# A change to a kernel

A Trainium2 kernel in raw Bass for eight cores. Each change is traced through the code before it is run; then its result is given, and at the end why.

## The inputs

From the reference program:

~~~python
kernel_name = 'mk_prb_d1_jaxref_1024_c22093'
def setup_inputs(seed: int = 0):
    np.random.seed(seed)
    _w = jnp.asarray
    def _L0_attn_setup():
        import jax, jax.numpy as jnp
        import numpy as np
        BSZ, T, DM, N = (8, 4096, 1024, 64)
        LN_EPS = 1e-05
        key = jax.random.key(seed)
        ks = jax.random.split(key, 7)
        return {'x': jax.random.normal(ks[0], (BSZ, T, DM), jnp.float32), 'log_A': jax.random.normal(ks[1], (DM, N), jnp.float32) * 0.01 - 4.0, 'B_param': jax.random.normal(ks[2], (DM, N), jnp.float32) * 0.01, 'C_param': jax.random.normal(ks[3], (DM, N), jnp.float32) * 0.01, 'D_param': jnp.ones((DM,), jnp.float32), 'log_dt': jax.random.normal(ks[4], (DM,), jnp.float32) * 0.01 - 4.0, 'ln_gamma': jnp.ones((DM,), jnp.float32), 'ln_beta': jnp.zeros((DM,), jnp.float32), 'W_out': jax.random.normal(ks[5], (DM, DM), jnp.float32) / np.sqrt(DM).astype(np.float32), 'b_out': jnp.zeros((DM,), jnp.float32)}
    _L0_attn_in = _L0_attn_setup()
    def _L0_ffn_setup():
        import jax, jax.numpy as jnp
        import numpy as np
        EMB = 1024
        FF = 4 * EMB
        def _ternary(w):
            scale = jnp.maximum(jnp.mean(jnp.abs(w)), 1e-08)
            w_t = jnp.clip(jnp.round(w / scale), -1.0, 1.0)
            return w + jax.lax.stop_gradient(w_t - w)
        key = jax.random.key(seed)
        kx, k1, k2, kb1, kb2 = jax.random.split(key, 5)
        x = jax.random.normal(kx, (4, 2048, EMB), dtype=jnp.float32)
        lim1 = 1.0 / np.sqrt(EMB)
        lim2 = 1.0 / np.sqrt(FF)
        W1 = jax.random.uniform(k1, (FF, EMB), jnp.float32, -lim1, lim1)
        b1 = jax.random.uniform(kb1, (FF,), jnp.float32, -lim1, lim1)
        W2 = jax.random.uniform(k2, (EMB, FF), jnp.float32, -lim2, lim2)
        b2 = jax.random.uniform(kb2, (EMB,), jnp.float32, -lim2, lim2)
        return {'x': x, 'W1': W1, 'b1': b1, 'W2': W2, 'b2': b2}
    _L0_ffn_in = _L0_ffn_setup()
    _d = {
        "L0_attn_x": _L0_attn_in["x"],
        "L0_attn_log_A": _L0_attn_in["log_A"],
        "L0_attn_B_param": _L0_attn_in["B_param"],
        "L0_attn_C_param": _L0_attn_in["C_param"],
        "L0_attn_D_param": _L0_attn_in["D_param"],
        "L0_attn_log_dt": _L0_attn_in["log_dt"],
        "L0_attn_ln_gamma": _L0_attn_in["ln_gamma"],
        "L0_attn_ln_beta": _L0_attn_in["ln_beta"],
        "L0_attn_W_out": _L0_attn_in["W_out"],
        "L0_attn_b_out": _L0_attn_in["b_out"],
        "L0_ffn_W1": _L0_ffn_in["W1"],
        "L0_ffn_b1": _L0_ffn_in["b1"],
        "L0_ffn_W2": _L0_ffn_in["W2"],
        "L0_ffn_b2": _L0_ffn_in["b2"],
    }
    _x0 = _d["L0_attn_x"]
    _d["L0_attn_x"] = jax.random.normal(jax.random.fold_in(jax.random.key(seed), 1), (8, 2048, 1024), dtype=_x0.dtype)
    del _x0
    return _d
~~~

## The kernel

This version passes the check below.

~~~python
import math
import numpy as np
from contextlib import ExitStack
import concourse.bass as bass
import concourse.mybir as mybir
from concourse.bass_utils import run_bass_kernel_spmd
F32 = mybir.dt.float32
BF16 = mybir.dt.bfloat16
FP8 = mybir.dt.float8e4
U8 = mybir.dt.uint8
U32 = mybir.dt.uint32
AF = mybir.ActivationFunctionType
ALU = mybir.AluOpType
AX = mybir.AxisListType
T, D, NS, L, M, FF = 2048, 1024, 64, 128, 16, 4096
NU = 4
KX = 5
NKX = KX + 1
PAIRS = [(k, j) for k in range(NKX) for j in range(k + 1)]
NR = len(PAIRS)
NV = NR + NKX + 1
RW = 64
LAM0 = math.exp(-8.0)
TSn = 2048.0
EPS = 1e-5
NB, BT, NF, NP = 4, 512, 32, 16
ONE8, MINUS8 = 56.0, 184.0
NRES = 7
W1_ORDER = [7, 8, 9, 0, 10, 11, 1, 12, 13, 2, 14, 3, 4, 15, 5, 6]
W1_RANK = {p: i for i, p in enumerate(W1_ORDER)}
STREAM_SLOT = {7: 2, 8: 1, 9: 0, 10: 2, 11: 1, 12: 0, 13: 1, 14: 0, 15: 0}
STREAM_PREV = {10: 7, 11: 8, 12: 9, 13: 11, 14: 12, 15: 14}
STREAM_USE = {p: sum(1 for q in STREAM_SLOT if q < p and STREAM_SLOT[q] == STREAM_SLOT[p])
              for p in STREAM_SLOT}
NMR = 2 * NKX
CW = (NKX + 1) * NMR
RWID = 3 * 512 + 3 * 128
K_ORDER = [NU] + list(range(NU))
BC_ORDER = [NU] + list(range(NU))
CUTS = [slice(0, 512), slice(512, 1024)]
LAST_CUTS = [slice(0, 512), slice(512, 768), slice(768, 1024)]
W2_ORDER = list(range(3, NP)) + [0, 1, 2]
def _host_constants():
    c = {}
    ii = np.arange(L, dtype=np.float64)
    dif = ii[None, :] - ii[:, None]
    mask = dif >= 0
    cP = np.zeros((128, (NU + 1) * 128), dtype=np.float64)
    for k in range(NU):
        cP[:, k * 128:(k + 1) * 128] = np.where(
            mask, np.exp(-LAM0 * np.maximum(dif, 0)) *
            (np.maximum(dif, 0) / TSn) ** k / math.factorial(k), 0.0)
    cP[:, NU * 128:] = np.eye(128)
    c["cP"] = cP.astype(np.float32)
    cQ = np.zeros((128, M * NR))
    cWE = np.zeros((NV, M * 128))
    for cc in range(M):
        tt = cc * 128 + ii
        for r, (k, j) in enumerate(PAIRS):
            cQ[:, cc * NR + r] = np.exp(LAM0 * tt) * (-tt / TSn) ** j / math.factorial(j)
            cWE[r, cc * 128:(cc + 1) * 128] = \
                np.exp(-LAM0 * tt) * (tt / TSn) ** (k - j) / math.factorial(k - j)
    rr = np.arange(T, dtype=np.float64)
    for k in range(NKX):
        cWE[NR + k, :] = np.cumsum(np.exp(-LAM0 * rr) * (rr / TSn) ** k / math.factorial(k))
    cWE[NR + NKX, :] = 1.0
    c["cQ"] = cQ.astype(np.float32)
    c["cWE"] = cWE.astype(np.float32)
    cC = np.zeros((128, CW))
    for hf in range(2):
        for k in range(NKX):
            cC[64 * hf:64 * hf + 64, k * NMR + 2 * k + hf] = 1.0
    cC[0:NMR, NKX * NMR:] = np.eye(NMR)
    cS = np.zeros((2 * NU, 2 * NU * 128))
    for r in range(2 * NU):
        cS[r, r * 128:(r + 1) * 128] = 1.0
    c["cS"] = cS.astype(np.float32)
    c["cC"] = cC.astype(np.float32)
    c["cID"] = np.eye(128, dtype=np.float32)
    return c
def build_nc():
    nc = bass.Bass("TRN2", target_bir_lowering=False)
    def din(name, shape):
        return nc.dram_tensor(name, shape, F32, kind="ExternalInput")
    x_in = din("x", [T, D])
    abc_in = din("abc", [128, 3 * 512])
    rows_in = din("rows", [2, RWID])
    par_in = din("par", [128, NF + 24])
    wo_in = din("wo", [4, 128, 2048])
    bout = din("bout", [D])
    w1_in = din("w1", [NP, 128, 2048])
    w2_in = din("w2", [NP, 128, 2048])
    b2 = din("b2", [D])
    cP_in = din("cP", [128, (NU + 1) * 128])
    cQ_in = din("cQ", [128, M * NR])
    cWE_in = din("cWE", [NV, M * 128])
    cC_in = din("cC", [128, CW])
    cS_in = din("cS", [2 * NU, 2 * NU * 128])
    cID_in = din("cID", [128, 128])
    out_t = nc.dram_tensor("out", [T, D], F32, kind="ExternalOutput")
    scr_yw = nc.dram_tensor("scr_yw", [T, D], F32)
    scr_t = nc.dram_tensor("scr_t", [128, 1], F32)
    cur = [16512]
    def place(size):
        at = cur[0]
        cur[0] = at + (size + 31) // 32 * 32
        assert cur[0] <= 229344, cur[0]
        return at
    def at(name, cols, dt, offset):
        return nc.alloc_sbuf_tensor_at(name, [128, cols], dt, offset=offset)
    a_W1Q = place(32768)
    a_W2Q = place(32768)
    a_H0 = place(32768)
    a_H1 = place(32768)
    a_H2 = place(32768)
    a_XT = place(32768)
    a_R = place(8192)
    a_MB = place(4096)
    a_ID = place(256)
    w1q8 = at("w1q8", NF * 1024, FP8, a_W1Q)
    w1qu = w1q8[:, :].bitcast(U8)
    w1qw = w1q8[:, :].bitcast(U32)
    w2q8 = at("w2q8", NF * 1024, FP8, a_W2Q)
    w2qu = w2q8[:, :].bitcast(U8)
    w2qw = w2q8[:, :].bitcast(U32)
    h = [at("h0", NF * BT, BF16, a_H0), at("h1", NF * BT, BF16, a_H1),
         at("h2", NF * BT, BF16, a_H2), at("h3", NF * BT, BF16, a_W1Q)]
    xT = at("xT", M * 1024, BF16, a_XT)
    res1 = [at(f"res1_{i}", 2048, F32, a_W1Q + 8192 * (i + 1)) for i in range(3)]
    kr = [at(f"kr{i}", 2048, F32, a_W2Q + 8192 * i) for i in range(4)]
    rw = [at("rwA", 2048, F32, a_W1Q), at("rwB", 2048, F32, a_XT + 24576),
          at("rwC", 2048, F32, a_XT + 16384)]
    g2 = [at(f"g2_{i}", 2048, F32, (a_H2 if i < 4 else a_H1) + 8192 * (i % 4))
          for i in range(8)]
    p2 = [at("p2_0", 2048, F32, a_XT), at("p2_1", 2048, F32, a_R),
          at("p2_2", 2048, F32, a_XT + 8192)]
    u = [[at(f"u{i}_{k}", D, BF16, a_H0 + 10240 * i + 2048 * k) for k in range(NU + 1)]
         for i in range(2)]
    xn = [at(f"xn{i}", D, BF16, a_H0 + 20480 + 2048 * i) for i in range(4)]
    yT = [at(f"yT{i}", D, BF16, a_H0 + 28672 + 2048 * i) for i in range(2)]
    woT = at("woT", 8 * 1024, BF16, a_H1)
    gm = [at(f"gm{k}", D, BF16, a_H1 + 16384 + 2048 * k) for k in range(NU + 1)]
    VTs = [at(f"VTs{i}", 512, BF16, a_H1 + 26624 + 1024 * i) for i in range(2)]
    Va = [at(f"Va{i}", 8 * RW, BF16, a_H1 + 28672 + 1024 * i) for i in range(2)]
    S = at("S", 8 * NR, F32, a_H1 + 30720)
    mst = at("mst", 8 * NR, F32, a_H1 + 31392)
    cQs = [at(f"cQsb{i}", NR, BF16, a_H1 + 32064 + 64 * i) for i in range(2)]
    gx = [at(f"gx{i}", 1024, F32, a_H2 + 4096 * i) for i in range(4)]
    yws = [at(f"yws{i}", D, F32, a_H2 + 16384 + 4096 * i) for i in range(2)]
    PF = at("PF", (NU + 1) * 128, F32, a_H2 + 28672)
    wv = [at("wv0", M * 128, BF16, a_H2 + 24576), at("wv1", M * 128, BF16, a_R)]
    PP = [at(f"PP{i}", (NU + 1) * 128, BF16, a_R + 4096 + 1280 * i) for i in range(2)]
    cQ = at("cQs", M * NR, F32, a_R + 6656)
    lA = at("lA_s", 512, F32, a_W2Q)
    lBC = at("lBC_s", 1024, F32, a_W2Q + 2048)
    lB, lC = lBC[:, 0:512], lBC[:, 512:1024]
    dte = at("dte", 512, F32, a_W2Q + 6144)
    lG = at("lG", 512, F32, a_W2Q + 8192)
    mrow = at("mrow", 512, F32, a_W2Q + 10240)
    rD = at("rD", 512, BF16, a_XT + 4096)
    selb = at("selb", 256, BF16, a_XT + 5120)
    wk = [at(f"wk{k}", 512, F32, a_W2Q + 12288 + 2048 * k) for k in range(NKX)]
    sel8 = at("sel8", 2 * NU * 128, BF16, a_W2Q + 24576)
    mrg = at("mrg", 512, BF16, a_W2Q + 26624)
    gh = at("gh", 512, F32, a_XT + 2048)
    rows = at("rows", RWID, F32, a_XT + 6144)
    cC = at("cCs", CW, F32, a_XT + 14336)
    xr = [at(f"xr{i}", D, F32, a_XT + 8192 * i) for i in range(2)]
    yr = [at(f"yr{i}", D, F32, a_XT + 4096 + 8192 * i) for i in range(2)]
    bo_bc = at("bo_bc", D, F32, a_XT + 16384)
    b2_bc = at("b2_bc", D, F32, a_XT + 20480)
    osb = [at(f"osb{i}", D, F32, a_XT + 24576 + 4096 * i) for i in range(2)]
    mb = [at(f"mb{i}", 2048, U8, a_MB + 2048 * i) for i in range(2)]
    mbw = [mb[i][:, :].bitcast(U32) for i in range(2)]
    junk = at("junk", 2048, BF16, a_MB)
    cID = at("cIDb", 128, BF16, a_ID)
    def small(name, cols, dt=F32):
        return at(name, cols, dt, place(cols * (2 if dt == BF16 else 4)))
    cst = small("cst", 4)
    bns = small("bns", M * 12)
    mv = small("mv", 2 * M)
    sd = small("sd", M)
    rstd = small("rstd", M)
    vt1 = small("vt1", M)
    y2 = small("y2", M)
    sd2 = small("sd2", M)
    rstd2 = small("rstd2", M)
    sa = small("sa", M)
    sb = small("sb", M)
    par = small("pars", NF + 24)
    b1s = par[:, 0:NF]
    gam8, bet8, D8 = (par[:, NF + 8 * i:NF + 8 * i + 8] for i in range(3))
    ab1 = small("ab1", NP)
    ab2 = small("ab2", NP)
    tot = small("tot", 4)
    thr = small("thr", 8)
    onesf = small("onesf", 128)
    dump = small("dump", 2)
    tb = small("tb", 128)
    nc.const_aps.register(F32, 0.0, cst[:, 0:1])
    nc.const_aps.register(F32, 1.0, cst[:, 1:2])
    pX = nc.alloc_psum_tensor("pX", [128, 1024], F32)
    pQ = nc.alloc_psum_tensor("pQ", [128, 1024], F32)
    pY = nc.alloc_psum_tensor("pY", [128, 1024], F32)
    pW = nc.alloc_psum_tensor("pW", [128, 1024], F32)
    ptile = [pQ, pY, pW, pX]
    pA = [t_[:, hf * 512:(hf + 1) * 512] for t_ in ptile for hf in range(2)]
    pO = [pX if i == M - 1 else pW for i in range(M)]
    xbank = [pX[:, 0:512].bitcast(BF16), pX[:, 512:1024].bitcast(BF16)]
    vbank = pQ[:, 512:1024].bitcast(BF16)
    st = ExitStack()
    def sem(name):
        return st.enter_context(nc.semaphore(name))
    def out_psum(e, n, cs):
        return ptile[0][:, 0:256] if n == 2 else ptile[e % 4][:, cs]
    def bc_row(t, off, n=128, width=D):
        return bass.AP(t, off, [[0, n], [1, width]])
    with st:
        d_rows = sem("d_rows")
        d_cC = sem("d_cC")
        d_lA = sem("d_lA")
        d_abc = sem("d_abc")
        d_x = [sem(f"d_x{i}") for i in range(4)]
        d_xl = [sem(f"d_xl{i}") for i in range(4)]
        d_par = sem("d_par")
        d_tab = sem("d_tab")
        d_cid = sem("d_cid")
        d_we = sem("d_we")
        d_wo = [sem(f"d_wo{i}") for i in range(2)]
        d_res1 = [sem(f"d_res1_{i}") for i in range(3)]
        d_kr = [sem(f"d_kr{i}") for i in range(4)]
        d_rw = [sem(f"d_rw{i}") for i in range(3)]
        d_g2 = [sem(f"d_g2_{i}") for i in range(8)]
        d_p2 = [sem(f"d_p2_{i}") for i in range(3)]
        d_yw = [sem(f"d_yw{i}") for i in range(2)]
        d_tot = sem("d_tot")
        d_tb = sem("d_tb")
        d_bias = sem("d_bias")
        d_xr = [sem(f"d_xr{i}") for i in range(2)]
        d_yr = [sem(f"d_yr{i}") for i in range(2)]
        d_out = [sem(f"d_out{i}") for i in range(2)]
        s_cst = sem("s_cst")
        s_zero = sem("s_zero")
        s_row = sem("s_row")
        s_exp = sem("s_exp")
        s_w = sem("s_w")
        s_rD = sem("s_rD")
        d_gh = sem("d_gh")
        d_sel = sem("d_sel")
        s_mrg = sem("s_mrg")
        s_bc = sem("s_bc")
        s_gm = sem("s_gm")
        s_mrow = sem("s_mrow")
        s_mev = sem("s_mev")
        s_mom = sem("s_mom")
        s_var = sem("s_var")
        s_sq1 = sem("s_sq1")
        s_rs = sem("s_rs")
        s_sq2 = sem("s_sq2")
        s_xn = sem("s_xn")
        s_T = sem("s_T")
        s_xTev = sem("s_xTev")
        s_u = sem("s_u")
        s_Q = sem("s_Q")
        s_S = sem("s_S")
        s_vm = sem("s_vm")
        s_vtr = sem("s_vtr")
        s_vt = sem("s_vt")
        s_ssm = sem("s_ssm")
        s_yTev = sem("s_yTev")
        s_wout = sem("s_wout")
        s_yWev = sem("s_yWev")
        s_ab1 = sem("s_ab1")
        s_ab2 = sem("s_ab2")
        s_tot1 = sem("s_tot1")
        s_tot2 = sem("s_tot2")
        s_sc = sem("s_sc")
        s_q1 = sem("s_q1")
        s_q2 = sem("s_q2")
        s_mm1 = sem("s_mm1")
        s_gelu = sem("s_gelu")
        s_mm2 = sem("s_mm2")
        s_ep = sem("s_ep")
        with nc.Block() as blk:
            @blk.sync
            def _(sy):
                sy.dma_start(rows[0:2, :], rows_in.ap()).then_inc(d_rows, 16)
                sy.dma_start(lA[:, :], abc_in.ap()[:, 0:512]).then_inc(d_lA, 16)
                sy.dma_start(lBC[:, :], abc_in.ap()[:, 512:1536]).then_inc(d_abc, 16)
                sy.wait_ge(d_lA, 16)
                for c in range(4):
                    sy.dma_start(gx[c][:, :],
                                 x_in.ap()[c * 128:(c + 1) * 128, :]).then_inc(d_x[c], 16)
                def load_x(c):
                    sy.wait_ge(s_xn, c - 3)
                    sy.dma_start(gx[c % 4][:, :],
                                 x_in.ap()[c * 128:(c + 1) * 128, :]).then_inc(d_xl[c % 4], 16)
                def load_w1_sum(p):
                    src = w1_in.ap()[p, :, :]
                    if p < 3:
                        sy.dma_start(res1[p][:, :], src).then_inc(d_res1[p], 16)
                    elif p < NRES:
                        if p == 3:
                            sy.wait_ge(s_mom, 1)
                            sy.wait_ge(s_bc, NU + 1)
                        sy.dma_start(kr[p - 3][:, :], src).then_inc(d_kr[p - 3], 16)
                    else:
                        sl = STREAM_SLOT[p]
                        if p in STREAM_PREV:
                            sy.wait_ge(s_ab1, W1_RANK[STREAM_PREV[p]] + 1)
                        sy.dma_start(rw[sl][:, :], src).then_inc(d_rw[sl], 16)
                load_x(4)
                load_x(5)
                sy.wait_ge(d_wo[0], 32)
                for n in range(NP):
                    load_w1_sum(W1_ORDER[n])
                    if n + 6 < M:
                        load_x(n + 6)
                def load_w1_again(n):
                    if n == 0:
                        sy.wait_ge(s_xn, 14)
                    elif n == 1:
                        sy.wait_ge(s_xn, 16)
                    elif n == 2:
                        sy.wait_ge(d_yw[0], 16 * 8)
                        sy.wait_ge(d_yw[1], 16 * 8)
                    elif n == 3:
                        sy.wait_ge(s_ssm, M)
                    elif n < 8:
                        sy.wait_ge(s_wout, M)
                    else:
                        sy.wait_ge(s_q1, NRES + 1)
                    sy.dma_start(g2[n % 8][:, :],
                                 w1_in.ap()[NRES + n, :, :]).then_inc(d_g2[n % 8], 16)
                def load_w2_sum(i):
                    if i < 4:
                        sy.wait_ge(s_q1, 3 + i + 1)
                    else:
                        sy.wait_ge(s_ab2, i - 3)
                    sy.dma_start(kr[i % 4][:, :],
                                 w2_in.ap()[W2_ORDER[i], :, :]).then_inc(d_kr[i % 4], 16)
                def load_w2(n):
                    if n == 0:
                        sy.wait_ge(s_mm1, NF)
                    elif n == 1:
                        sy.wait_ge(s_ssm, M)
                    elif n == 2:
                        sy.wait_ge(s_mm1, 2 * NF)
                    else:
                        sy.wait_ge(s_q2, n + 1)
                    sy.dma_start(p2[n % 3][:, :], w2_in.ap()[3 + n, :, :]).then_inc(d_p2[n % 3], 16)
                for n in (0, 1, 3, 4, 2, 5, 6, 7, 8):
                    load_w1_again(n)
                for i in range(NP):
                    load_w2_sum(i)
                load_w2(0)
                load_w2(1)
                sy.wait_ge(s_tot2, 1)
                sy.dma_start(scr_t.ap(), tot[:, 1:2]).then_inc(d_tot, 16)
                sy.wait_ge(d_tot, 16)
                sy.dma_start(tb[:, :], bc_row(scr_t, 0, 128, 128)).then_inc(d_tb, 16)
                for n in range(2, NP - 3):
                    load_w2(n)
                sy.wait_ge(s_mm1, 3 * NF)
                sy.dma_start(bo_bc[:, :], bc_row(bout, 0)).then_inc(d_bias, 16)
                sy.dma_start(b2_bc[:, :], bc_row(b2, 0)).then_inc(d_bias, 16)
                def load_xy(e):
                    sl = slice(e * 128, (e + 1) * 128)
                    if e >= 2:
                        sy.wait_ge(s_ep, e - 1)
                    else:
                        sy.wait_ge(s_q2, NP)
                    sy.dma_start(xr[e % 2][:, :], x_in.ap()[sl, :]).then_inc(d_xr[e % 2], 16)
                    sy.dma_start(yr[e % 2][:, :], scr_yw.ap()[sl, :]).then_inc(d_yr[e % 2], 16)
                load_xy(0)
                load_xy(1)
                for e in range(M - 1):
                    sy.wait_ge(s_ep, e + 1)
                    sy.dma_start(out_t.ap()[e * 128:(e + 1) * 128, :],
                                 osb[e % 2][:, :]).then_inc(d_out[e % 2], 16)
                    if e + 2 < M:
                        load_xy(e + 2)
                for i, cs in enumerate(LAST_CUTS):
                    sy.wait_ge(s_ep, M + i)
                    sy.dma_start(out_t.ap()[(M - 1) * 128:M * 128, cs],
                                 osb[1][:, cs]).then_inc(d_out[1], 16)
                sy.wait_ge(d_out[0], 16 * 8)
                sy.wait_ge(d_out[1], 16 * (7 + len(LAST_CUTS)))
            @blk.gpsimd
            def _(gp):
                gp.memset(wv[0][:, :], 0.0)
                gp.memset(wv[1][:, :], 0.0)
                gp.memset(Va[0][:, :], 0.0)
                gp.memset(Va[1][:, :], 0.0).then_inc(s_zero, 1)
                gp.dma_start(cID[:, :], cID_in.ap()).then_inc(d_cid, 16)
                gp.dma_start(sel8[0:2 * NU, :], cS_in.ap()).then_inc(d_sel, 16)
                gp.dma_start(cQ[:, :], cQ_in.ap()).then_inc(d_tab, 16)
                gp.dma_start(PF[:, :], cP_in.ap()).then_inc(d_tab, 16)
                gp.wait_ge(s_zero, 1)
                gp.dma_start(wv[0][0:NV, :], cWE_in.ap()).then_inc(d_we, 16)
                gp.dma_start(wv[1][RW:RW + NV, :], cWE_in.ap()).then_inc(d_we, 16)
                gp.wait_ge(d_x[1], 16)
                for q in range(4):
                    gp.dma_start(woT[:, q * 2048:(q + 1) * 2048],
                                 wo_in.ap()[q, :, :]).then_inc(d_wo[q // 2], 16)
                def store_yw(i):
                    gp.wait_ge(s_yWev, i + 1)
                    gp.dma_start(scr_yw.ap()[i * 128:(i + 1) * 128, :],
                                 yws[i % 2][:, :]).then_inc(d_yw[i % 2], 16)
                for i in range(M):
                    store_yw(i)
            @blk.scalar
            def _(ac):
                ac.dma_start(gh[0:2 * NU, :], bass.AP(rows_in, 512, [[0, NU], [RWID, 2], [1, 512]])
                             ).then_inc(d_gh, 16)
                ac.dma_start(cC[:, :], cC_in.ap()).then_inc(d_cC, 16)
                ac.dma_start(par[:, :], par_in.ap()).then_inc(d_par, 16)
                ac.wait_ge(s_cst, 1)
                ac.activation(dump[:, 0:1], cst[:, 0:1], AF.Exp)
                ac.wait_ge(d_lA, 16)
                ac.activation(lA[:, :], lA[:, :], AF.Exp).then_inc(s_exp, 1)
                ac.wait_ge(s_row, 1)
                ac.activation(dte[:, :], pY[:, 0:512], AF.Exp).then_inc(s_exp, 1)
                ac.activation(dump[:, 1:2], cst[:, 0:1], AF.Sqrt, bias=cst[:, 2:3])
                mv3 = mv.ap().rearrange("p (c two) -> p c two", two=2)
                def gm_evict(i):
                    k = BC_ORDER[i]
                    ac.wait_ge(s_bc, i + 1)
                    ps = pW if i % 2 == 0 else pY
                    ac.activation(gm[k][:, :], ps[:, :], AF.Copy, bias=0.0,
                                  scale=1.0).then_inc(s_gm, 1)
                def sqrt1(g):
                    ac.wait_ge(s_var, g + 1)
                    ac.activation(sd.ap().unsqueeze(2)[:, 2 * g:2 * g + 2, :],
                                  mv3[:, 2 * g:2 * g + 2, 1:2], AF.Sqrt,
                                  bias=cst[:, 2:3]).then_inc(s_sq1, 1)
                def sqrt2(g):
                    ac.wait_ge(s_rs, g + 1)
                    ac.activation(sd2[:, 2 * g:2 * g + 2], y2[:, 2 * g:2 * g + 2], AF.Sqrt,
                                  bias=cst[:, 2:3]).then_inc(s_sq2, 1)
                def normalise(c):
                    ac.wait_ge(s_rs, c // 2 + 1)
                    if c >= 4:
                        ac.wait_ge(s_Q, c - 3)
                    ac.activation(xn[c % 4][:, :], gx[c % 4][:, :], AF.Identity,
                                  bias=sb[:, c:c + 1],
                                  scale=rstd[:, c:c + 1]).then_inc(s_xn, 1)
                def xT_evict(c):
                    ac.wait_ge(s_T, c + 1)
                    if c == 8:
                        ac.wait_ge(s_ab1, W1_RANK[10] + 1)
                    if c == 12:
                        ac.wait_ge(s_ab1, W1_RANK[13] + 1)
                    ac.activation(xT[:, c * 1024:(c + 1) * 1024], xbank[c % 2],
                                  AF.Copy, bias=0.0, scale=1.0).then_inc(s_xTev, 1)
                def VT_evict(c):
                    ac.wait_ge(s_vtr, c + 1)
                    if c >= 2:
                        ac.wait_ge(s_ssm, c - 1)
                    ac.activation(VTs[c % 2][:, :], vbank[:, 0:512], AF.Copy,
                                  bias=0.0, scale=1.0).then_inc(s_vt, 1)
                def abs1(n):
                    p = W1_ORDER[n]
                    if p >= NRES:
                        sl = STREAM_SLOT[p]
                        ac.wait_ge(d_rw[sl], 16 * (STREAM_USE[p] + 1))
                        src = dst = rw[sl]
                    else:
                        if p < 3:
                            ac.wait_ge(d_res1[p], 16)
                            src = res1[p]
                        else:
                            ac.wait_ge(d_kr[p - 3], 16)
                            src = kr[p - 3]
                        ac.wait_ge(s_ab1, n)
                        dst = junk
                    ac.activation(dst[:, :], src[:, :], AF.Abs,
                                  accum_out=ab1[:, n:n + 1]).then_inc(s_ab1, 1)
                def yT_evict(i):
                    ac.wait_ge(s_ssm, i + 1)
                    if i >= 2:
                        ac.wait_ge(s_wout, i - 1)
                    ac.activation(yT[i % 2][:, :], pY[:, :], AF.Copy,
                                  bias=0.0, scale=1.0).then_inc(s_yTev, 1)
                def yW_evict(i):
                    ac.wait_ge(s_wout, i + 1)
                    if i >= 2:
                        ac.wait_ge(d_yw[i % 2], 16 * (i // 2))
                    ac.activation(yws[i % 2][:, :], pO[i][:, :], AF.Copy,
                                  bias=0.0, scale=1.0).then_inc(s_yWev, 1)
                gm_evict(0)
                sqrt1(0)
                normalise(0)
                sqrt2(0)
                gm_evict(1)
                gm_evict(2)
                ac.activation(mrow[0:NMR, :], pQ[0:NMR, 512:1024], AF.Copy, bias=0.0,
                              scale=1.0).then_inc(s_mev, 1)
                gm_evict(3)
                gm_evict(4)
                normalise(1)
                xT_evict(0)
                VT_evict(0)
                xT_evict(1)
                yT_evict(0)
                VT_evict(1)
                sqrt1(1)
                normalise(2)
                sqrt2(1)
                normalise(3)
                sqrt1(2)
                for c in range(1, M):
                    yT_evict(c)
                    if c == 1:
                        xT_evict(2)
                    if c + 2 < M:
                        xT_evict(c + 2)
                    if c + 1 < M:
                        VT_evict(c + 1)
                    if c + 3 < M:
                        normalise(c + 3)
                    if c % 2 == 1 and c // 2 + 2 < 8:
                        sqrt2(c // 2 + 2)
                    if c < M - 1:
                        abs1(c - 1)
                    if c >= M - 2:
                        abs1(c)
                    if c % 2 == 0 and c // 2 + 2 < 8:
                        sqrt1(c // 2 + 2)
                    yW_evict(c - 1)
                yW_evict(M - 1)
                def gelu(b, f):
                    n = b * NF + f
                    ac.wait_ge(s_mm1, n + 1)
                    ac.activation(h[b][:, f * BT:(f + 1) * BT], pA[n % 8], AF.Gelu,
                                  bias=b1s[:, f:f + 1]).then_inc(s_gelu, 1)
                def abs2(i):
                    ac.wait_ge(d_kr[i % 4], 16 * (i // 4 + 2))
                    if i < 13:
                        dst = kr[i % 4]
                    else:
                        ac.wait_ge(s_ab2, i)
                        dst = junk
                    ac.activation(dst[:, :], kr[i % 4][:, :], AF.Abs,
                                  accum_out=ab2[:, i:i + 1]).then_inc(s_ab2, 1)
                done = 0
                for b in range(NB):
                    for f in range(NF):
                        gelu(b, f)
                        if done < NP and b * NF + f == 24 + 3 * done:
                            abs2(done)
                            done += 1
            @blk.vector
            def _(dv):
                dv.memset(cst[:, 0:1], 0.0)
                dv.memset(cst[:, 1:2], 1.0)
                dv.memset(cst[:, 2:3], EPS)
                dv.memset(cst[:, 3:4], 0.0)
                dv.memset(onesf[:, :], 1.0)
                dv.memset(tot[:, :], 0.0).then_inc(s_cst, 1)
                mv3 = mv.ap().rearrange("p (c two) -> p c two", two=2)
                def stats(c):
                    if c < 4:
                        dv.wait_ge(d_x[c], 16)
                    else:
                        dv.wait_ge(d_xl[c % 4], 16 * (c // 4))
                    dv.bn_stats(bns[:, c * 12:c * 12 + 6], gx[c % 4][:, 0:512])
                    dv.bn_stats(bns[:, c * 12 + 6:c * 12 + 12], gx[c % 4][:, 512:1024])
                def aggregate(g):
                    dv.bn_aggr(mv[:, 4 * g:4 * g + 2], bns[:, 24 * g:24 * g + 12])
                    dv.bn_aggr(mv[:, 4 * g + 2:4 * g + 4],
                               bns[:, 24 * g + 12:24 * g + 24]).then_inc(s_var, 1)
                def stats_pair(g):
                    stats(2 * g)
                    stats(2 * g + 1)
                    dv.drain()
                    aggregate(g)
                def finish_pair(g):
                    cs = slice(2 * g, 2 * g + 2)
                    dv.wait_ge(s_sq1, g + 1)
                    dv.reciprocal(rstd[:, cs], sd[:, cs])
                    dv.drain()
                    dv.tensor_tensor(vt1.ap().unsqueeze(2)[:, cs, :], mv3[:, cs, 1:2],
                                     rstd.ap().unsqueeze(2)[:, cs, :], ALU.mult)
                    dv.scalar_tensor_tensor(sb.ap().unsqueeze(2)[:, cs, :], mv3[:, cs, 0:1], -1.0,
                                            rstd.ap().unsqueeze(2)[:, cs, :],
                                            ALU.mult, ALU.mult)
                    dv.drain()
                    dv.tensor_tensor(y2[:, cs], vt1[:, cs], rstd[:, cs],
                                     ALU.mult).then_inc(s_rs, 1)
                    dv.tensor_scalar(sa[:, cs], rstd[:, cs], 1.0, None, ALU.add)
                def finish_pair2(g):
                    cs = slice(2 * g, 2 * g + 2)
                    dv.wait_ge(s_sq2, g + 1)
                    dv.reciprocal(rstd2[:, cs], sd2[:, cs])
                    dv.drain()
                def power(k):
                    dv.tensor_tensor(wk[k][:, :], wk[k - 1][:, :], lG[:, :],
                                     ALU.mult).then_inc(s_w, 1)
                dv.wait_ge(d_rows, 16)
                dv.tensor_tensor(rD[0:2, :], rows[0:2, 512:1024], rows[0:2, 1024:1536], ALU.mult)
                dv.tensor_copy(selb[0:2, :], rows[0:2, 1664:1920]).then_inc(s_rD, 1)
                dv.wait_ge(s_exp, 2)
                dv.tensor_tensor(lA[:, :], lA[:, :], dte[:, :], ALU.mult)
                dv.wait_ge(d_abc, 16)
                dv.tensor_tensor(lB, lB, dte[:, :], ALU.mult)
                dv.drain()
                dv.tensor_tensor(wk[0][:, :], lC, lB, ALU.mult).then_inc(s_w, 1)
                dv.tensor_scalar(lG[:, :], lA[:, :], LAM0, -TSn, ALU.subtract, ALU.mult)
                dv.drain()
                power(1)
                dv.drain()
                power(2)
                dv.drain()
                power(3)
                stats(0)
                dv.drain()
                power(4)
                stats(1)
                dv.drain()
                power(5)
                aggregate(0)
                finish_pair(0)
                dv.wait_ge(s_mrow, 1)
                dv.wait_ge(d_gh, 16)
                dv.tensor_tensor(mrg[0:2 * NU, :], pQ[0:2 * NU, 512:1024], gh[0:2 * NU, :],
                                 ALU.mult).then_inc(s_mrg, 1)
                v3 = [Va[i].ap().rearrange("p (b r) -> p b r", r=RW) for i in range(2)]
                m3 = mst.ap().rearrange("p (b r) -> p b r", r=NR)
                S3 = S.ap().rearrange("p (b r) -> p b r", r=NR)
                q3 = pQ[:, 0:8 * NR].rearrange("p (b r) -> p b r", r=NR)
                def state_factors():
                    mom = pQ[:, 0:8 * NKX].rearrange("p (k b) -> p k b", b=8)
                    dv.wait_ge(s_mom, 1)
                    dv.wait_ge(d_par, 16)
                    dv.wait_ge(s_zero, 1)
                    for i in range(2):
                        dv.tensor_tensor(
                            v3[i][:, :, NR:NR + NKX],
                            mom.rearrange("p k b -> p b k"),
                            bet8.unsqueeze(2).to_broadcast([128, 8, NKX]), ALU.mult)
                        dv.tensor_tensor(v3[i][:, :, NR + NKX:NR + NKX + 1],
                                         D8.unsqueeze(2), bet8.unsqueeze(2), ALU.mult)
                    for k in range(NKX):
                        r0 = k * (k + 1) // 2
                        inst = dv.tensor_tensor(
                            m3[:, :, r0:r0 + k + 1],
                            mom[:, k, :].unsqueeze(2).to_broadcast([128, 8, k + 1]),
                            gam8.unsqueeze(2).to_broadcast([128, 8, k + 1]), ALU.mult)
                    inst.then_inc(s_vm, 1)
                def make_u(c):
                    dv.wait_ge(s_xn, c + 1)
                    if c >= 2:
                        dv.wait_ge(s_ssm, c - 1)
                    if c == 0:
                        finish_pair2(0)
                        dv.wait_ge(d_tab, 32)
                    dv.tensor_scalar(cQs[c % 2][:, :], cQ[:, c * NR:(c + 1) * NR],
                                     rstd2[:, c:c + 1], None, ALU.mult)
                    dv.tensor_scalar(PP[c % 2][:, :], PF[:, :], rstd2[:, c:c + 1], None, ALU.mult)
                    for k in K_ORDER:
                        if c == 0 and k == NU - 2:
                            state_factors()
                        if c == 0:
                            dv.wait_ge(s_gm, BC_ORDER.index(k) + 1)
                        inst = dv.tensor_tensor(u[c % 2][k][:, :], xn[c % 4][:, :], gm[k][:, :],
                                                ALU.mult)
                    inst.then_inc(s_u, 1)
                def make_V(c):
                    dv.wait_ge(s_Q, c)
                    if c == 1:
                        dv.tensor_copy(S3[:, :, :], q3).then_inc(s_S, 1)
                    else:
                        dv.tensor_tensor(S3[:, :, :], S3[:, :, :], q3, ALU.add).then_inc(s_S, 1)
                    dv.drain()
                    if c >= 2:
                        dv.wait_ge(s_vtr, c - 1)
                    dv.tensor_tensor(v3[c % 2][:, :, 0:NR], S3[:, :, :], m3[:, :, :],
                                     ALU.mult).then_inc(s_vm, 1)
                make_u(0)
                make_u(1)
                make_V(1)
                stats(2)
                stats(3)
                dv.drain()
                aggregate(1)
                finish_pair(1)
                finish_pair2(1)
                for c in range(M):
                    if c % 2 == 1 and c // 2 + 2 < 8:
                        finish_pair(c // 2 + 2)
                    if 2 <= c + 1 < M:
                        make_V(c + 1)
                    if 2 <= c + 1 < M:
                        make_u(c + 1)
                    if c % 2 == 0 and c // 2 + 2 < 8:
                        stats_pair(c // 2 + 2)
                    if c % 2 == 1 and c // 2 + 2 < 8:
                        finish_pair2(c // 2 + 2)
                def set_threshold(src, o):
                    dv.tensor_scalar(thr[:, o:o + 1], src, 1.0 / (FF * D), 1e-8,
                                     ALU.mult, ALU.max)
                    dv.drain()
                    dv.tensor_scalar(thr[:, o + 1:o + 2], thr[:, o:o + 1], 0.5, None, ALU.mult)
                    dv.tensor_scalar(thr[:, o + 2:o + 3], thr[:, o:o + 1], -0.5, None, ALU.mult)
                    dv.drain()
                def quant(src, dst8, dstw, p, o, done):
                    cs = slice(p * 2048, (p + 1) * 2048)
                    ws = slice(p * 512, (p + 1) * 512)
                    dv.tensor_scalar(mb[p % 2][:, :], src[:, :], thr[:, o + 2:o + 3], MINUS8,
                                     ALU.is_lt, ALU.mult)
                    dv.tensor_scalar(dst8[:, cs], src[:, :], thr[:, o + 1:o + 2], ONE8,
                                     ALU.is_gt, ALU.mult)
                    dv.drain()
                    dv.tensor_tensor(dstw[:, ws], dstw[:, ws], mbw[p % 2],
                                     ALU.bitwise_or).then_inc(done, 1)
                dv.wait_ge(s_ab1, NP)
                dv.tensor_reduce(tot[:, 0:1], ab1[:, :], AX.X, ALU.add).then_inc(s_tot1, 1)
                dv.wait_ge(s_sc, 1)
                set_threshold(pQ[:, 0:1], 0)
                for p in range(NP):
                    if p < 3:
                        src = res1[p]
                    elif p < NRES:
                        src = kr[p - 3]
                    else:
                        n = p - NRES
                        dv.wait_ge(d_g2[n % 8], 16 * (n // 8 + 1))
                        src = g2[n % 8]
                    quant(src, w1qu, w1qw, p, 0, s_q1)
                dv.wait_ge(s_ab2, NP)
                dv.tensor_reduce(tot[:, 1:2], ab2[:, :], AX.X, ALU.add).then_inc(s_tot2, 1)
                dv.wait_ge(d_tb, 16)
                dv.tensor_reduce(tot[:, 2:3], tb[:, :], AX.X, ALU.add)
                dv.drain()
                set_threshold(tot[:, 2:3], 4)
                for p in range(NP):
                    if p < 3:
                        src = kr[p + 1]
                    else:
                        n = p - 3
                        dv.wait_ge(d_p2[n % 3], 16 * (n // 3 + 1))
                        src = p2[n % 3]
                    quant(src, w2qu, w2qw, p, 4, s_q2)
                dv.wait_ge(d_bias, 32)
                dv.tensor_tensor(bo_bc[:, :], bo_bc[:, :], b2_bc[:, :], ALU.add)
                dv.drain()
                for e in range(M):
                    i = e % 2
                    dv.wait_ge(d_xr[i], 16 * (e // 2 + 1))
                    dv.wait_ge(d_yr[i], 16 * (e // 2 + 1))
                    dv.scalar_tensor_tensor(xr[i][:, :], xr[i][:, :], sa[:, e:e + 1],
                                            yr[i][:, :], ALU.mult, ALU.add)
                    dv.drain()
                    dv.scalar_tensor_tensor(xr[i][:, :], bo_bc[:, :], sb[:, e:e + 1],
                                            xr[i][:, :], ALU.add, ALU.add)
                    dv.drain()
                    if e >= 2:
                        dv.wait_ge(d_out[i], 16 * (e // 2))
                    for n, cs in enumerate(LAST_CUTS if e == M - 1 else CUTS):
                        dv.wait_ge(s_mm2, 2 * e + n + 1)
                        inst = dv.tensor_tensor(osb[i][:, cs], out_psum(e, n, cs), xr[i][:, cs],
                                                ALU.add)
                        if e == M - 1 or n == 1:
                            inst.then_inc(s_ep, 1)
            @blk.tensor
            def _(te):
                def bc_pair(ps, k):
                    for hf in range(2):
                        r = 2 * k + hf
                        inst = te.matmul(ps[:, hf * 512:(hf + 1) * 512],
                                         sel8[0:2 * NU, r * 128:(r + 1) * 128], mrg[0:2 * NU, :],
                                         start=True, stop=True)
                    inst.then_inc(s_bc, 1)
                def transpose_x(c):
                    te.wait_ge(s_xn, c + 1)
                    if c >= 2:
                        te.wait_ge(s_xTev, c - 1)
                    for b in range(8):
                        inst = te.transpose(xbank[c % 2][:, b * 128:(b + 1) * 128],
                                            xn[c % 4][:, b * 128:(b + 1) * 128], cID[:, :])
                    inst.then_inc(s_T, 1)
                def chunk_Q(c):
                    te.wait_ge(s_u, c + 1)
                    if c >= 1:
                        te.wait_ge(s_S, c)
                    for b in range(8):
                        inst = te.matmul(pQ[:, b * NR:(b + 1) * NR],
                                         xn[c % 4][:, b * 128:(b + 1) * 128], cQs[c % 2][:, :],
                                         start=True, stop=True)
                    inst.then_inc(s_Q, 1)
                def transpose_V(c):
                    te.wait_ge(s_vm, c + 1)
                    if c >= 1:
                        te.wait_ge(s_vt, c)
                    for i in range(4):
                        inst = te.transpose(vbank[:, i * 128:(i + 1) * 128],
                                            Va[c % 2][:, i * 128:(i + 1) * 128], cID[:, :])
                    inst.then_inc(s_vtr, 1)
                def ssm_local(c):
                    te.wait_ge(s_u, c + 1)
                    if c >= 1:
                        te.wait_ge(s_yTev, c)
                    for hb in range(2):
                        for k in K_ORDER:
                            for b in range(4 * hb, 4 * hb + 4):
                                bs = slice(b * 128, (b + 1) * 128)
                                te.matmul(pY[:, bs], u[c % 2][k][:, bs],
                                          PP[c % 2][:, k * 128:(k + 1) * 128],
                                          start=(k == K_ORDER[0] and b == 4 * hb), stop=False)
                def ssm_state(c):
                    te.wait_ge(s_vt, c + 1)
                    for b in range(8):
                        inst = te.matmul(pY[:, b * 128:(b + 1) * 128],
                                         VTs[c % 2][:, (b // 2) * 128:(b // 2 + 1) * 128],
                                         wv[b % 2][:, c * 128:(c + 1) * 128],
                                         start=False, stop=(b % 4 == 3))
                    inst.then_inc(s_ssm, 1)
                def wout(i):
                    te.wait_ge(s_yTev, i + 1)
                    if i == M - 1:
                        te.wait_ge(s_xTev, M)
                    elif i >= 1:
                        te.wait_ge(s_yWev, i)
                    for hf in range(2):
                        if i == 0:
                            te.wait_ge(d_wo[hf], 32)
                        for b in range(8):
                            q = hf * 4096 + b * 512
                            inst = te.matmul(pO[i][:, hf * 512:(hf + 1) * 512],
                                             yT[i % 2][:, b * 128:(b + 1) * 128],
                                             woT[:, q:q + 512],
                                             start=(b == 0), stop=(b == 7))
                    inst.then_inc(s_wout, 1)
                te.wait_ge(d_rows, 16)
                te.matmul(pY[:, 0:512], rows[0:2, 1536:1664], rows[0:2, 0:512],
                          start=True, stop=True).then_inc(s_row, 1)
                te.wait_ge(s_rD, 1)
                for hf in range(2):
                    inst = te.matmul(pW[:, hf * 512:(hf + 1) * 512],
                                     selb[0:2, hf * 128:(hf + 1) * 128], rD[0:2, :],
                                     start=True, stop=True)
                inst.then_inc(s_bc, 1)
                def moment(k):
                    te.wait_ge(s_w, k + 1)
                    inst = te.matmul(pQ[0:NMR, 512:1024], cC[:, k * NMR:(k + 1) * NMR],
                                     wk[k][:, :], start=(k == 0), stop=(k == NKX - 1))
                    if k == NKX - 1:
                        inst.then_inc(s_mrow, 1)
                def moment_columns():
                    te.wait_ge(s_mev, 1)
                    mom = pQ[:, 0:8 * NKX].rearrange("p (k h j) -> p j k h", h=2, j=4)
                    for j in range(4):
                        inst = te.matmul(mom[:, j, :, :], mrow[0:NMR, j * 128:(j + 1) * 128],
                                         cC[0:NMR, NKX * NMR:CW], start=True, stop=True)
                    inst.then_inc(s_mom, 1)
                te.wait_ge(d_cC, 16)
                for k in range(NKX):
                    moment(k)
                def keep_clock(n):
                    for _ in range(n):
                        te.matmul(pX[:, 512:640], cID[:, :], cID[:, :], start=True, stop=True)
                te.wait_ge(s_exp, 2)
                te.wait_ge(d_cid, 16)
                te.wait_ge(d_sel, 16)
                keep_clock(8)
                te.wait_ge(s_mrg, 1)
                bc_pair(pY, 0)
                te.wait_ge(s_gm, 1)
                bc_pair(pW, 1)
                keep_clock(8)
                transpose_x(0)
                keep_clock(8)
                moment_columns()
                te.wait_ge(s_gm, 2)
                bc_pair(pY, 2)
                keep_clock(8)
                te.wait_ge(s_gm, 3)
                bc_pair(pW, 3)
                keep_clock(10)
                transpose_V(0)
                keep_clock(10)
                transpose_x(1)
                chunk_Q(0)
                te.wait_ge(s_gm, NU + 1)
                te.wait_ge(d_we, 32)
                for c in range(M):
                    if c >= 1 and c + 1 < M:
                        chunk_Q(c)
                    ssm_local(c)
                    ssm_state(c)
                    if c == 1:
                        transpose_x(2)
                    if c >= 1 and c + 2 < M:
                        transpose_x(c + 2)
                    if c + 1 < M:
                        transpose_V(c + 1)
                    if c >= 1:
                        wout(c - 1)
                te.wait_ge(s_S, M - 1)
                te.wait_ge(s_tot1, 1)
                te.matmul(pQ[:, 0:1], onesf[:, :], tot[:, 0:1],
                          start=True, stop=True).then_inc(s_sc, 1)
                wout(M - 1)
                def mm1(b, f):
                    n = b * NF + f
                    if b == 0:
                        te.wait_ge(s_q1, f // 2 + 1)
                    if n == 1:
                        te.wait_ge(s_vt, M)
                    if n == 2:
                        te.wait_ge(s_yTev, M)
                    if n == 4:
                        te.wait_ge(s_yWev, M - 1)
                    if n == 6:
                        te.wait_ge(s_yWev, M)
                    if n >= 8:
                        te.wait_ge(s_gelu, n - 7)
                    x3 = xT[:, b * 4096:(b + 1) * 4096].rearrange("p (c k t) -> p k c t", c=4, k=8)
                    for k in range(8):
                        inst = te.matmul(pA[n % 8],
                                         w1q8[:, f * 1024 + k * 128:f * 1024 + (k + 1) * 128],
                                         x3[:, k, :, :], start=(k == 0), stop=(k == 7))
                    inst.then_inc(s_mm1, 1)
                def mm2(b):
                    for tk in range(4):
                        e = b * 4 + tk
                        cuts = LAST_CUTS if e == M - 1 else CUTS
                        if e < 4:
                            te.wait_ge(s_gelu, 3 * NF + 24 + 2 * e + 2)
                        else:
                            te.wait_ge(s_ep, e - 3)
                        for n, cs in enumerate(cuts):
                            if n == 2:
                                te.wait_ge(s_ep, M - 3)
                            for f in range(NF):
                                if e == 0 and cs.start == 0 and f % 2 == 0:
                                    te.wait_ge(s_q2, f // 2 + 1)
                                inst = te.matmul(
                                    out_psum(e, n, cs),
                                    h[b][:, f * BT + tk * 128:f * BT + (tk + 1) * 128],
                                    w2q8[:, f * 1024 + cs.start:f * 1024 + cs.stop],
                                    start=(f == 0), stop=(f == NF - 1))
                            inst.then_inc(s_mm2, 1)
                for b in range(NB):
                    for f in range(NF):
                        mm1(b, f)
                for b in range(NB):
                    mm2(b)
    return nc
def kernel(**inputs):
    consts = _host_constants()
    nc = build_nc()
    f = {k: np.asarray(v, dtype=np.float32) for k, v in inputs.items()}
    def halves(a):
        return a.reshape(2, 512, NS).transpose(0, 2, 1).reshape(128, 512)
    def cols(a):
        return a.reshape(8, 128).T
    sel = np.zeros((2, 384), dtype=np.float32)
    for r in range(2):
        sel[r, 64 * r:64 * r + 64] = 1.0
        sel[r, 128 * (r + 1):128 * (r + 2)] = 1.0
    shared = {
        "abc": np.ascontiguousarray(np.concatenate(
            [halves(f["L0_attn_log_A"]), halves(f["L0_attn_B_param"]),
             halves(f["L0_attn_C_param"])], axis=1)),
        "rows": np.ascontiguousarray(np.concatenate(
            [f["L0_attn_log_dt"].reshape(2, 512), f["L0_attn_ln_gamma"].reshape(2, 512),
             f["L0_attn_D_param"].reshape(2, 512), sel], axis=1)),
        "par": np.ascontiguousarray(np.concatenate(
            [f["L0_ffn_b1"].reshape(NF, 128).T, cols(f["L0_attn_ln_gamma"]),
             cols(f["L0_attn_ln_beta"]), cols(f["L0_attn_D_param"])], axis=1)),
        "wo": np.ascontiguousarray(
            f["L0_attn_W_out"].T.reshape(2, 4, 128, 2, 512).transpose(3, 0, 2, 1, 4)
            .reshape(4, 128, 2048)),
        "bout": f["L0_attn_b_out"],
        "w1": np.ascontiguousarray(
            f["L0_ffn_W1"].reshape(NP, 2, 128, 8, 128).transpose(0, 4, 1, 3, 2)
            .reshape(NP, 128, 2048)),
        "w2": np.ascontiguousarray(
            f["L0_ffn_W2"].T.reshape(NP, 2, 128, D).transpose(0, 2, 1, 3).reshape(NP, 128, 2048)),
        "b2": f["L0_ffn_b2"],
    }
    shared.update(consts)
    x = f["L0_attn_x"]
    in_maps = []
    for i in range(8):
        mm = dict(shared)
        mm["x"] = np.ascontiguousarray(x[i])
        in_maps.append(mm)
    res = run_bass_kernel_spmd(nc, in_maps, core_ids=list(range(8)))
    return np.stack([np.asarray(r["out"], dtype=np.float32) for r in res.results])
~~~

## The check

Each version is built for the chip and then run in the instruction-level simulator with its race detector on. The run must end, and the outputs must be finite and agree with the reference within bounds. A version can fail by a data race, a semaphore race, a deadlock, NaN or inf, wrong values, a read of memory that it has not written, or a refusal by the build. The simulator fills memory that was never written with NaN and refuses most reads of bytes that still belong to an earlier tile.

## Change 1, to the kernel above

~~~diff
--- before.py
+++ after.py
@@ -508,13 +508,14 @@
                 normalise(2)
                 sqrt2(1)
                 normalise(3)
-                sqrt1(2)
                 for c in range(1, M):
                     yT_evict(c)
                     if c == 1:
                         xT_evict(2)
                     if c + 2 < M:
                         xT_evict(c + 2)
+                    if c == 1:
+                        sqrt1(2)
                     if c + 1 < M:
                         VT_evict(c + 1)
                     if c + 3 < M:
~~~

### Trace

1. The diff, hunk by hunk. On the ScalarE queue, `sqrt1(2)` is removed from just before `for c in range(1, M)`. It is inserted at trip c=1, after `xT_evict(3)` and before `VT_evict(2)`. It reads mv pair 2, writes sd[:,4:6], waits s_var>=3 and increments s_sq1. No buffer, bank or shape changes.

2. New ScalarE order near the move: `sqrt1(1)`, `normalise(2)`, `sqrt2(1)`, `normalise(3)`, `yT_evict(1)`, `xT_evict(2)`, `xT_evict(3)`, `sqrt1(2)`, `VT_evict(2)`, `normalise(4)`, `sqrt2(2)`, `abs1(0)`, `yW_evict(0)`. At c=2, `c // 2 + 2` is 3, so `sqrt1(3)` follows. The last in-loop call is c=10, with g=7. Each g from 0 to 7 still occurs once and in rising order, so `dv.wait_ge(s_sq1, g + 1)` still names the right pair.

3. Who waits for the moved increment? VectorE at its c=1 calls `finish_pair(2)`, with wait s_sq1>=3, before `make_V(2)` and `make_u(2)`. Could ScalarE now need something VectorE produces only after that wait? Three waits now stand in front of `sqrt1(2)`: s_ssm>=2, s_T>=3 and s_T>=4.

4. s_ssm>=2 is `ssm_state(1)`. TensorE reaches it through `chunk_Q(1)` (s_u>=2, s_S>=1), `ssm_local(1)` (s_u>=2, s_yTev>=1) and s_vt>=2. `make_u(1)` and `make_V(1)` stand before the VectorE loop and give s_u=2, s_S=1 and s_vm=2 (one from `state_factors`, one from `make_V(1)`). `transpose_V(1)` needs s_vm>=2 and s_vt>=1, and `VT_evict(1)` and `yT_evict(0)` precede the moved call. None of these needs `finish_pair(2)`.

5. s_T>=3 and s_T>=4: TensorE at c=1 runs `transpose_x(2)` (s_xn>=3, s_xTev>=1), then `transpose_x(3)` (s_xn>=4, s_xTev>=2), both ahead of `transpose_V(2)`. `normalise(2)` and `normalise(3)` need s_rs>=2, from `finish_pair(1)`, fed by `sqrt1(1)`; all are earlier. xT evictions 0 and 1 are also earlier.

6. The nearest cycle is `transpose_V(2)`: it needs s_vm>=3 from `make_V(2)`, which is behind `finish_pair(2)`. On TensorE it comes after both transposes that ScalarE needs. On ScalarE its consumer `VT_evict(2)` follows `sqrt1(2)`. So the chain is `sqrt1(2)`, `finish_pair(2)`, `make_V(2)`, `transpose_V(2)`, `VT_evict(2)`, with no loop back.

7. Does `sqrt1(2)` get its own input? s_var>=3 comes from `stats_pair(2)` at VectorE c=0, which waits d_xl[0] and d_xl[1] at 16. Sync issues `load_x(4)` and `load_x(5)` on s_xn>=1 and >=2, before its d_wo wait. Satisfied. `make_u(2)` wants s_ssm>=1, already met.

8. What did the removed wait cover? `yT_evict(1)` and xT evictions 2 and 3 used to run after s_var>=3. yT[1] lies at a_H0+30720, its first write, clear of u and xn. xT chunk 2 covers a_XT+4096..6144, over rD and selb; chunk 3 covers 6144..8192, inside rows. The VectorE reads of rows end before `.then_inc(s_rD, 1)`, and much later VectorE work is behind s_var>=1 and >=2, which ScalarE still waits on. The TensorE reads of rows, rD and selb end with s_row and s_bc=1, both waited for by ScalarE. The cover does not rest on s_var=3.

9. PSUM: `yT_evict(1)` reads pY after s_ssm>=2, and `ssm_local(2)` waits s_yTev>=2. The xT evictions read the pX banks after s_T; the next writers, `transpose_x(4)` and `transpose_x(5)`, wait s_xTev>=3 and >=4. `sqrt1` uses no PSUM, so a bank collision as the Trainium skill's PSUM page describes cannot come from it.

10. Data after the move: `normalise(4)` waits s_rs>=3, and `sqrt2(2)` the same, both after `sqrt1(2)` in queue order. `finish_pair(2)` reads sd[:,4:6] after s_sq1=3. The Sqrt table set may switch at another point, which changes cost and not values; the loads are placed by the compiler, as the ScalarE page of the Trainium skill says.

11. Weighing: the riskiest effect is `finish_pair(2)` now being held behind `xT_evict(3)`. It closes because `transpose_x(3)` stands before `transpose_V(2)` on TensorE and needs only s_xn=4 and s_xTev=2. Ordering and values are kept, so the forecast is a pass.

Verdict before the run: it passes the check (chance of passing: 96 in 100).

### Result

The version passed the check.

## Why change 1 passed

A near version deadlocked:

~~~text
DeadlockException: Deadlock detected!
simulate(): machine quiescent with 5 timeline(s) still parked — deadlock:
  Core 0: ACT waits for PE, PE waits for DVE, DVE waits for ACT.
  Core 0: ACT is stuck at I-497 (EventSemaphore, just before kernel.py:460): s_vtr (Sem175) is 2 and must be >= 3. PE I-2083 (Matmult, kernel.py:798) would add 1, but comes 5 instructions after I-2078, where PE is stuck; 13 more instructions would add to it.
[cut]
~~~

From that version to this one:

~~~diff
--- before.py
+++ after.py
@@ -515,8 +515,8 @@
                     if c + 2 < M:
                         xT_evict(c + 2)
+                    if c == 1:
+                        sqrt1(2)
                     if c + 1 < M:
                         VT_evict(c + 1)
-                    if c == 1:
-                        sqrt1(2)
                     if c + 3 < M:
                         normalise(c + 3)
~~~

At c=1 VectorE runs `finish_pair(2)`, which waits `dv.wait_ge(s_sq1, g + 1)` with g=2, before `make_V(2)`. So everything in front of `sqrt1(2)` on ScalarE must be reachable without `make_V(2)`. It is here. `yT_evict(1)` needs s_ssm>=2, and `xT_evict(2)` and `xT_evict(3)` need s_T>=3 and >=4. TensorE issues `ssm_state(1)`, `transpose_x(2)` and `transpose_x(3)` ahead of `transpose_V(2)`, and their inputs come from `make_V(1)`, `make_u(1)`, `VT_evict(1)`, `normalise(2)` and `normalise(3)`.

The line that keeps it right is `if c == 1: sqrt1(2)` placed before `VT_evict(c + 1)`. The near version puts it after. There ScalarE stops in `VT_evict(2)`: "s_vtr (Sem175) is 2 and must be >= 3". I-2083 is the last of the four transposes of `transpose_V(2)`. I-2078, five earlier, is then its first wait, `te.wait_ge(s_vm, c + 1)` with value 3, since two waits precede the four transposes. VectorE would raise s_vm in `make_V(2)`, but is parked in `finish_pair(2)` on s_sq1>=3: the message says "DVE waits for ACT", and by the code ScalarE, stopped in `VT_evict(2)`, has already given every other signal that VectorE waits for up to `make_V(2)`. That closes the cycle. The deciding rule, that each queue stops at its unmet wait, comes from the code and the message.

On a chip. No chip run of this version is shown, and a pass in the simulator leaves that open.

The trace in hindsight. The forecast was right. Step 6 decided it: it sets out the chain `sqrt1(2)`, `finish_pair(2)`, `make_V(2)`, `transpose_V(2)`, `VT_evict(2)`, and the near version's deadlock is that chain closed into a loop. Steps 4 and 5 supply the other half, that s_ssm>=2 and s_T>=3 and >=4 are met without `finish_pair(2)`. The run settles the doubt about progress, and it met no fault in the xT writes over rD, selb and rows that step 8 examined. The cost of the table-set switch in step 10 was not run.

To carry over. When a signalling instruction is moved later on an in-order queue, list each wait it now stands behind, and follow each to its producer on the other queues. None of those producers may sit behind a wait for the moved signal.
